# A change to a kernel

A Trainium2 kernel in raw Bass. Each change is traced through the code before it is run; then its result is given, and at the end why.

## The kernel

This version passes the check below. Parts that the changes do not touch are left out, as marked.

~~~python
from contextlib import ExitStack
import numpy as np
import concourse.bass as bass
from concourse import mybir
F32 = mybir.dt.float32
I32 = mybir.dt.int32
BF16 = mybir.dt.bfloat16
U16 = mybir.dt.uint16
ALU = mybir.AluOpType
ACT = mybir.ActivationFunctionType
N = 6250
E = 100000
D = 160
BN = 123
NB = 51
NPAD = BN * NB
LAST = N - (NB - 1) * BN
EC = 782
EPAD = 128 * EC
NOKEY = NPAD - 1
G = 4
GE = 128 * G
NG = 252
ROWS = EPAD + GE
RA, RB = 36, 72
CHA, CHB = 34, 16
NCHA = EC // CHA
SB0, SB1 = 102, 144
SBU = (2, 0, 2, 0)
NT0 = 49
SLOOP = NT0 * sum(SBU)
assert SB0 + 2 * SLOOP + 2 * SB1 == EC and EC % CHA == 0
BLK, LAG = 4, 10
ND2, KT2 = 13, 3
NBK = -(-NB // BLK)
def chunks(c0, n):
    return [(c, min(CHB, c0 + n - c)) for c in range(c0, c0 + n, CHB)]
BCH = [chunks(0, SB0), chunks(SB0 + SLOOP, SB1), chunks(SB0 + 2 * SLOOP + SB1, SB1)]
BL0 = [SB0, SB0 + SLOOP + SB1]
MAGIC = 12582912.0
C_S, C_X = float(np.sin(np.pi / 8)), float(np.cos(np.pi / 8))
R3 = float(np.sqrt(3.0))
LAYERS = [
# ... lines 44 to 48 left out
YC, SRCC, LOCC = 30, 34, 35
SHC, DSTC, LOCB, POSC = 64, 69, 70, 71
_INS = [
# ... lines 52 to 60 left out
def program(nc, A, out):
    ctx = ExitStack()
    with ctx:
        def sb(name, shape, dt=F32):
            return ctx.enter_context(nc.sbuf_tensor(name, shape, dt))
        def sem(name):
            return ctx.enter_context(nc.semaphore(name))
        TA = nc.dram_tensor("TA", (ROWS, RA), F32).ap()
        TB = nc.dram_tensor("TB", (ROWS, RB), F32).ap()
        PB = nc.dram_tensor("PB", (EPAD, RB - 64), F32).ap()
        HT = nc.dram_tensor("HT", (NPAD, D), F32).ap()
        SC = nc.dram_tensor("SC", (NPAD, 192), F32).ap()
        X = sb("X", [BN, NB, D])
        ACC = sb("ACC", [128, NB * 4 * BN])
        WK = sb("WK", [128, 11736])
        NP = WK[:, 8704:11736]
        PS = ctx.enter_context(nc.psum_tensor("PS", [128, 4096], F32))
        ident = sb("ident", [128, 128])
# ... lines 79 to 81 left out
        SA, SCC = sb("SA", [BN, NB]), sb("SCC", [BN, NB])
        STT = sb("STT", [BN, NB, 6])
        MV = sb("MV", [BN, NB, 2])
        VE, RS, NM = sb("VE", [BN, NB]), sb("RS", [BN, NB]), sb("NM", [BN, NB])
        ANG, KK, SN, CS = sb("ANG", [BN, NB]), sb("KK", [BN, NB]), sb("SN", [BN, NB]), sb("CS", [BN, NB])
        TI = [sb("TIA", [64, 256], I32), sb("TIB", [64, 256], I32)]
        BKO = [sb("BKOA", [128, 256]), sb("BKOB", [128, 256])]
        NIF = sb("NIF", [1, 1])
        NI = [sb("NIA", [1, 1], I32), sb("NIB", [1, 1], I32)]
        FLG = sb("FLG", [1, 1], I32)
        WS = [sb("WS0", [64, 128]), sb("WS1", [128, 128]), sb("WS2", [64, 160]), sb("WS3", [64, 128])]
        KV = [sb("KV0", [96, 192]), sb("KV1", [96, 2, 192]), sb("KV2", [96, 192]), sb("KV3", [96, 192])]
        F1 = [sb(f"F1_{l}", [p["kf"], p["hid"]]) for l, p in enumerate(LAYERS)]
        F2 = [sb(f"F2_{l}", [p["hid"], p["wn"]]) for l, p in enumerate(LAYERS)]
        OS = [ACC[0:96, 24000 + o:24000 + o + n] for o, n in ((0, 64), (64, 128), (192, 96), (288, 64))]
        OV = [ACC[0:p, 24352 + o:24352 + o + n] for o, n, p in ((0, 32, 96), (32, 64, 96), (96, 32, 128), (128, 32, 96))]
        OS[1], OV[1] = (t.rearrange("p (a n) -> p a n", a=2) for t in (OS[1], OV[1]))
        WO = [sb(f"WO{l}", [p["ch"], p["nch"], (160, 320, 192, 160)[l]]) for l, p in enumerate(LAYERS)]
        L3W = sb("L3W", [96, 1])
        ZERO = sb("ZERO", [128, 1])
        RSC = sb("RSC", [128, 2])
        def wk(a, n, p=128):
            return WK[0:p, a:a + n]
# ... lines 105 to 110 left out
        PX = ACC[:, 0:EC * (RB - 64)].rearrange("p (c f) -> p c f", f=RB - 64)
# ... lines 112 to 114 left out
        kf, bq, cum, pos = (ACC[:, tb0 + i * EC:tb0 + (i + 1) * EC] for i in range(4))
        bb = ACC[:, tb0 + 4 * EC:tb0 + 4 * EC + 391].bitcast(BF16)
        z16 = ACC[:, tb0 + 4 * EC + 391:tb0 + 4 * EC + 782].bitcast(BF16)
        LT, ONE = NP[:, 0:128], NP[:, 128:256]
        CNT, INC, OFF = (NP[:, 256 + i * NB:256 + (i + 1) * NB] for i in range(3))
        CF = NP[:, 410:411]
        GI, CMP, BASF = NP[:, 640:896], NP[0:NB, 896:1152], NP[:, 1152:1408]
        GRP, DD, DDB, NGF = NP[0:NB, 411:412], NP[0:NB, 412:413], NP[0:NB, 1408:1536], NP[0:1, 413:414]
        ICC = NP[0:NB, 414:415]
        at = 0
        def take(n, p=128):
            nonlocal at
            v = WK[0:p, at:at + n]
            at += n
            return v
        TT = [take(G * RB) for _ in range(4)]
        GB = [take(G * D).rearrange("p (t f) -> p t f", t=G) for _ in range(2)]
        ET = [take(GE) for _ in range(2)]
        HH = [take(GE) for _ in range(2)]
        OH = [take(G * BN).rearrange("p (t f) -> p t f", t=G) for _ in range(2)]
        MS = [take(G * 480) for _ in range(2)]
# ... lines 136 to 138 left out
        tt_ = [take(G * 64).rearrange("p (t f) -> p t f", t=G) for _ in range(1)] * 2
        tp = [take(G * 96).rearrange("p (t c f) -> p t c f", t=G, c=3) for _ in range(1)] * 2
        tw = take(G * 160).rearrange("p (t c f) -> p t c f", t=G, c=5)
        tx = take(G * 96).rearrange("p (t c f) -> p t c f", t=G, c=3)
        assert at <= 11736, at
        SL = [tw.rearrange("p t c f -> p (t c f)")[:, i * 2 * RB:(i + 1) * 2 * RB] for i in range(4)]
        stageM = [WK[:, 5464 + i * CHB * RB:5464 + (i + 1) * CHB * RB] for i in range(2)]
        h = [NP[0:BN, i * 160:(i + 1) * 160] for i in range(4)]
        hT = [NP[:, 640 + i * 384:1024 + i * 384].rearrange("p (a n) -> p a n", a=3) for i in range(2)]
        EV = [NP[0:BN, 1408 + i * 352:1760 + i * 352] for i in range(2)]
        SK = [NP[0:BN, 2112 + i * 192:2304 + i * 192] for i in range(2)]
        OUTB = WK[0:BN, 0:NB * D].rearrange("p (j d) -> p j d", j=NB)
        SB = 10
        SK3 = [WK[0:BN, NB * D + i * SB * D:NB * D + (i + 1) * SB * D].rearrange("p (j d) -> p j d", j=SB) for i in range(2)]
        OO = [WK[0:BN, 2432 + i * 192:2624 + i * 192] for i in range(2)]
        SG = [WK[0:BN, 2816 + i * 96:2912 + i * 96] for i in range(2)]
        FP = [WK[0:BN, 3008 + i * 160:3168 + i * 160] for i in range(2)]
        hz = [WK[0:BN, 3328 + i * 320:3648 + i * 320] for i in range(2)]
        RW = [NP[0:96, 1856 + i * 96:1952 + i * 96] for i in range(4)]
        RWT = [NP[0:96, 2368 + i * 96:2464 + i * 96] for i in range(4)]
        RW3s, RW3v = NP[0:96, 2880:2944], NP[0:96, 2944:2976]
        def bank(i, n=512, p=128):
            return PS[0:p, i * 512:i * 512 + n]
        psW = [PS[:, i * 1024:(i + 1) * 1024].rearrange("p (t f) -> p t f", t=G) for i in range(2)]
        psH, psT = bank(4), bank(5)
        psA = [bank(6), bank(7)]
        psN = [bank(0), bank(1)]
        psO = [bank(i) for i in (2, 3, 0, 1)]
        psC = [bank(4), bank(5)]
# ... lines 168 to 170 left out
        s_d, s_a, s_p = sem("s_d"), sem("s_a"), sem("s_p")
# ... lines 172 to 181 left out
        s_h, s_tp, s_ht, s_po, s_ev, s_xn = (sem(n) for n in ("s_h", "s_tp", "s_ht", "s_po", "s_ev", "s_xn"))
        s_hd = [[sem(f"s_hd{l}{i}") for i in range(2)] for l in range(4)]
        s_oo, s_xo, s_wz, s_wo, s_pa, s_ox, s_tl = (sem(n) for n in ("s_oo", "s_xo", "s_wz", "s_wo", "s_pa", "s_ox", "s_tl"))
# ... lines 185 to 190 left out
        class Edge:
            def __init__(self, l):
                self.L = [sem(f"e{l}_L{i}") for i in range(4)]
                self.G = [sem(f"e{l}_G{i}") for i in range(2)]
                self.T, self.E, self.F1, self.S, self.F2, self.M, self.A, self.V, self.D, self.N = (
                    sem(f"e{l}_{n}") for n in ("T", "E", "F1", "S", "F2", "M", "A", "V", "D", "N"))
        EG = [Edge(l) for l in range(4)]
        block = ctx.enter_context(nc.Block())
        NKEYS = 2
        loads = []
        def kron(l, a, col, W):
            t = KV[l][:, a, :] if l == 1 else KV[l][:, :]
            for c in range(3):
                loads.append((t[32 * c:32 * c + 32, col + 32 * c:col + 32 * c + 32], W))
# ... lines 205 to 227 left out
        places = []
# ... lines 229 to 241 left out
        def ended(lo, t):
            j = t - 1 if lo == 2 else t
            return j // BLK if 0 <= j < NB and (j % BLK == BLK - 1 or j == NB - 1) else None
        def htile(l, j):
            return slice(j * BN, (j + 1) * BN)
        @block.sync
        def _(eng):
# ... lines 249 to 265 left out
            for c in range(0, EC, CHA):
                if k >= 2:
                    eng.wait_ge(s_free, k - 1)
                eng.dma_start(stage[k % 2][:, 0:CHA * RA], v[:, c * RA:(c + CHA) * RA]).then_inc(s_stg[k % 2], 16)
                k += 1
            eng.wait_ge(s_tb, 1)
            eng.dma_start(PB.rearrange("(p c) f -> p (c f)", p=128), ACC[:, 0:EC * (RB - 64)]).then_inc(s_px, 16)
            eng.wait_ge(s_px, 16)
            ev = A["eb"].rearrange("(p c) f -> p c f", p=128)
            pv = PB.rearrange("(p c) f -> p c f", p=128)
            def rows_b(t, c, m, sm):
                st = t[:, 0:m * RB].rearrange("p (c f) -> p c f", f=RB)
                eng.dma_start(st[:, :, 0:64], ev[:, c:c + m, :] if isinstance(c, int) else ev[:, bass.ds(c, m), :])\
                   .then_inc(sm, 16)
                eng.dma_start(st[:, :, 64:RB], pv[:, c:c + m, :] if isinstance(c, int) else pv[:, bass.ds(c, m), :])\
                   .then_inc(sm, 16)
# ... lines 282 to 287 left out
            for d, o in places:
                eng.dma_start(d, o).then_inc(s_wo, 16)
            def put(j):
                eng.wait_ge(s_xo, NB * 3 + j + 1)
                r = BN if j < NB - 1 else LAST
                eng.dma_start(out[j * BN:j * BN + r, :], X[0:r, j, :]).then_inc(s_out, 16)
            for l, p in enumerate(LAYERS):
                e, b = EG[l], 0 if p["t"] == "A" else 1
                R, T = (RA, TA) if b == 0 else (RB, TB)
# ... lines 297 to 303 left out
                n = eng.value_load(NI[b][0:1, 0:1], min_val=NT0 + 1, max_val=NG // 4 - 1)
                def load(i, u):
                    eng.wait_ge(e.M, i * 4 + (u + 1))
                    if l == 2:
                        eng.wait_ge(e.N, i * 4 + (u + 1))
                    r = eng.value_load(TI[b][32:33, bass.ds(i * 4 + (u + 1), 1)], min_val=0, max_val=EPAD)
                    eng.dma_start(TT[u][:, 0:G * R], T[bass.ds(r, GE), :].rearrange("(p t) f -> p (t f)", t=G))\
                       .then_inc(e.L[u], 16)
                if l < 2:
                    def slot(i, u):
                        if not isinstance(i, int) or l:
                            eng.wait_ge(s_bs[u], i * (16 * SBU[u]) + 16 * SBU[u] * NT0 * l)
                            eng.sem_inc(s_sp, 1)
                        rows_b(SL[u], i * sum(SBU) + (BL0[l] + sum(SBU[:u])), SBU[u], s_bl[u])
                    for u in range(4):
                        load(0, u)
                    eng.wait_ge(s_xn, NB * (l + 1))
                    for i in range(2):
                        eng.wait_ge(s_hd[l][i], 16 * (NB - NB // 2 if i == 0 else NB // 2))
                    for u in (0, 2):
                        slot(0, u)
# ... lines 325 to 387 left out
            def fill(st, sl):
                eng.tensor_copy(st[:, :, SRCC:SRCC + 1].bitcast(I32), keyB[:, sl].unsqueeze(2)).then_inc(s_prep, 1)
                eng.tensor_scalar(st[:, :, LOCC:LOCC + 1], keyA[:, sl].unsqueeze(2), 1.0, None, ALU.add).then_inc(s_prep, 1)
            def place(T, ps, st, sm):
                for q in range(st.shape[1]):
                    eng.indirect_dma_start(out=T[:, :], out_offset=bass.IndirectOffsetOnAxis(ap=ps(q), axis=0),
                                           in_=st[:, q, :], in_offset=None).then_inc(sm, 16)
# ... lines 395 to 456 left out
                def gather(i, u):
                    idx = TT[u][:, 0:G * R].rearrange("p (t f) -> p t f", t=G)
                    eng.wait_ge(e.L[u], i * 16 + 16)
                    eng.wait_ge(e.M, i * 4 + (u + 3))
                    eng.sem_inc(s_go, 1)
                    for t in range(G):
                        eng.indirect_dma_start(
                            out=GB[u % 2][:, t, :], out_offset=None, in_=HT[:, :],
                            in_offset=bass.IndirectOffsetOnAxis(ap=idx[:, t, vc:vc + 1].bitcast(I32), axis=0))\
                           .then_inc(e.G[u % 2], 16)
                def scatter(i, u):
                    r = SBU[u]
                    st = SL[u][:, 0:r * RB].rearrange("p (c f) -> p c f", f=RB)
                    eng.wait_ge(s_bl[u], i * 32 + (32 * NT0 * l + 32))
                    eng.sem_inc(s_go, 1)
                    place(TB, lambda q: st[:, q, POSC:POSC + 1].bitcast(I32), st, s_bs[u])
# ... lines 473 to 482 left out
        def _(eng):
# ... lines 484 to 508 left out
            def phase(lo, ln):
# ... lines 510 to 564 left out
                if lo is not None:
                    eng.wait_ge(s_wo, 16 * len(places))
                if lo == 3:
                    for j in range(NB):
# ... lines 569 to 583 left out
            for l, p in enumerate(LAYERS):
# ... lines 585 to 588 left out
                R = RA if b == 0 else RB
                eng.wait_ge(s_xn, base + NB)
                eng.wait_ge(s_ev, base + NB)
                eng.wait_ge(s_bk, NKEYS)
                n = eng.value_load(NI[b][0:1, 0:1], min_val=NT0 + 1, max_val=NG // 4 - 1)
                def edge_t(i, u, d):
                    u2, c = (u + d) % 4, (u + d) // 4
                    ef = TT[u2][:, 0:G * R].rearrange("p (t f) -> p t f", t=G)
                    eng.wait_ge(e.L[u2], i * 16 + (16 * c + 16))
                    if not (isinstance(i, int) and i * 4 + u + d == 0):
                        eng.wait_ge(e.E, i * 4 + (u + d))
                    eng.sem_inc(s_pe, 1)
                    for t in range(G):
                        m = eng.transpose(psT[0:kf_, t * 128:(t + 1) * 128], ef[:, t, p["c0"]:p["c0"] + kf_], ident[:, :])
                    m.then_inc(e.T, 1)
                def edge_f1(i, u, d):
                    q = (u + d) % 2
                    eng.wait_ge(e.E, i * 4 + (u + d + 1))
                    if not (isinstance(i, int) and i * 4 + u + d == 0):
                        eng.wait_ge(e.S, i * 4 + (u + d))
                    eng.sem_inc(s_pe, 1)
                    eng.matmul(psH[0:hid, :], F1[l][:, :], ET[q][0:kf_, :], start=True, stop=True).then_inc(e.F1, 1)
                def edge_f2(i, u, d):
                    q = (u + d) % 2
                    eng.wait_ge(e.S, i * 4 + (u + d + 1))
                    eng.wait_ge(e.M, i * 4 + (u + d + 3))
                    for t in range(G):
                        m = eng.matmul(psW[q][:, t, 0:wn], HH[q][0:hid, t * 128:(t + 1) * 128], F2[l][:, :],
                                       start=True, stop=True)
                    m.then_inc(e.F2, 1)
                def edge_a(i, u):
                    q = u % 2
                    ms = MS[q][:, 0:G * nm].rearrange("p (t f) -> p t f", t=G)
                    eng.wait_ge(e.M, i * 4 + (u + 5))
                    if l == 2:
                        eng.wait_ge(e.N, i * 4 + (u + 5))
                    eng.wait_ge(e.V, i * 4 + (u + 1))
                    for k in range(nch):
                        for t in range(G):
                            m = eng.matmul(psA[q][0:ch, k * BN:(k + 1) * BN], ms[:, t, k * ch:(k + 1) * ch], OH[q][:, t, :],
                                           start=(t == 0), stop=(t == G - 1))
                    m.then_inc(e.A, 1)
                edge_t(0, 0, 0)
                edge_t(0, 0, 1)
                edge_t(0, 0, 2)
                edge_f1(0, 0, 0)
                edge_f1(0, 0, 1)
                edge_f2(0, 0, 0)
                eng.wait_ge(s_az, l + 1)
                eng.matmul(psA[1][0:ch, 0:nch * BN], ACC[0:1, 0:ch], ACC[0:1, 0:nch * BN], start=True, stop=True).then_inc(e.A, 1)
                with eng.Fori(0, n) as i:
                    for u in range(4):
# ... lines 641 to 644 left out
                eng.wait_ge(e.T, n * 4 + 3)
                eng.wait_ge(e.F1, n * 4 + 2)
                eng.wait_ge(e.F2, n * 4 + 1)
                eng.wait_ge(e.E, n * 4 + (2 if l == 2 else 3))
                eng.wait_ge(e.S, n * 4 + 2)
                eng.wait_ge(s_le, l + 1)
                phase(l, l + 1 if l < 3 else None)
        @block.scalar
        def _(eng):
            own = 0
            eng.wait_ge(s_sq, 1)
            eng.activation(bq, bq, ACT.Sqrt, scale=1.0 / 3.0).then_inc(s_sqd, 1)
            def phase(lo, ln):
                def root(k):
                    eng.wait_ge(s_ve, ln * NBK + k + 1)
                    sl = slice(k * BLK, min(NB, (k + 1) * BLK))
                    eng.activation(VE[:, sl], VE[:, sl], ACT.Sqrt).then_inc(s_sd, 1)
# ... lines 662 to 674 left out
                def evac(j):
                    base = ln * NB
                    eng.wait_ge(s_po, base + j + 1)
                    if j >= 2:
                        eng.wait_ge(s_hd[ln][j % 2], (32 if ln >= 2 else 16) * (j // 2))
                    if base + j >= 2:
                        eng.wait_ge(s_xn, base + j - 1)
                    w = 352 if ln == 2 else 320
                    eng.activation(EV[j % 2][:, 0:w], nR[j % 2][0:BN, 0:w], ACT.Copy,
                                   scale=Z1[:, j:j + 1] if ln in (0, 3) else 1.0).then_inc(s_ev, 1)
                def store(j):
                    eng.wait_ge(s_ev, ln * NB + j + 1)
                    eng.dma_start(HT[htile(ln, j), :], EV[j % 2][:, 0:160]).then_inc(s_hd[ln][j % 2], 16)
                    if ln >= 2:
                        k = 192 if ln == 2 else 160
                        eng.dma_start(SC[htile(ln, j), 0:k], EV[j % 2][:, 160:160 + k]).then_inc(s_hd[ln][j % 2], 16)
                def gate(j):
                    eng.wait_ge(s_o, j + 1)
                    if j >= 2:
                        eng.wait_ge(s_xo, 2 * NB + j - 1)
                    eng.activation(SG[j % 2], OO[j % 2][:, 0:96], ACT.Sigmoid).then_inc(s_sg, 1)
                def clear(j):
                    if j == 0:
                        eng.wait_ge(s_wz, 5)
                        if lo == 1:
                            a = NB * LAYERS[1]["nch"] * BN
                            eng.activation(ACC[:, a:], ZERO[:, :].to_broadcast([128, NB * BN]), ACT.Copy)
                    eng.wait_ge(s_oo, lo * NB + j + 1)
                    m = LAYERS[lo]["nch"] * BN
                    x = eng.activation(ACC[:, j * m:(j + 1) * m], ZERO[:, :].to_broadcast([128, m]), ACT.Copy)
                    if j == NB - 1:
                        x.then_inc(s_az, 1)
                def spare(j):
                    eng.wait_ge(s_oo, lo * NB + j + 1)
                    eng.activation(OUTB[:, j, :], psO[j % 4][0:BN, 0:160], ACT.Copy).then_inc(s_ox, 1)
# ... lines 710 to 736 left out
            for l, p in enumerate(LAYERS):
# ... lines 738 to 742 left out
                def edge_e(i, u, d):
                    eng.wait_ge(e.T, i * 4 + (u + d + 1))
                    if not (isinstance(i, int) and i * 4 + u + d < 2):
                        eng.wait_ge(e.F1, i * 4 + (u + d - 1))
                    eng.activation(ET[(u + d) % 2][0:kf_, :], psT[0:kf_, :], ACT.Copy).then_inc(e.E, 1)
                def edge_s(i, u, d):
                    eng.wait_ge(e.F1, i * 4 + (u + d + 1))
                    if not (isinstance(i, int) and i * 4 + u + d < 2):
                        eng.wait_ge(e.F2, i * 4 + (u + d - 1))
                    eng.activation(HH[(u + d) % 2][0:hid, :], psH[0:hid, :], p["fn"], scale=p["scale"]).then_inc(e.S, 1)
                if l == 2:
                    eng.sem_inc(e.N, 4)
                edge_e(0, 0, 0)
                edge_e(0, 0, 1)
                if l != 2:
                    edge_e(0, 0, 2)
                edge_s(0, 0, 0)
                edge_s(0, 0, 1)
                def edge_n(i, u):
                    q = u % 2
                    tb = TT[u][:, 0:G * RB].rearrange("p (t f) -> p t f", t=G)
                    m4 = MS[q][:, 0:G * 480].rearrange("p (t f) -> p t f", t=G)
                    eng.wait_ge(e.D, i * (4 * ND2) + (u * ND2 + KT2))
                    for t in range(G):
                        for c in range(3):
                            m = eng.activation(m4[:, t, 96 + 128 * c:160 + 128 * c], tt_[q][:, t, :], ACT.Copy,
                                               scale=tb[:, t, SHC + c:SHC + c + 1])
                    m.then_inc(e.N, 1)
                with eng.Fori(0, n) as i:
                    for u in range(4):
                        if l == 2:
                            edge_n(i, u)
                            edge_e(i, u, 2)
                            edge_s(i, u, 2)
                        else:
                            edge_s(i, u, 2)
                            edge_e(i, u, 3)
                eng.wait_ge(s_le, l + 1)
                phase(l, l + 1 if l < 3 else None)
        @block.vector
        def _(eng):
            own = 0
            def v(ins):
                nonlocal own
                own += 1
                ins.then_inc(s_d, 1)
                return own
            def w_(k=None):
                eng.wait_ge(s_d, own if k is None else k)
            eng.wait_ge(s_key, 32)
            eng.wait_ge(s_nx, 16)
            v(eng.memset(z16, 0.0))
            def rank(ps, b, sm):
                k = 0
                v_ = 0
                for q in range(NB):
                    t = (cum, kf)[q % 2]
                    eng.tensor_tensor_scan(t, masks[:, q, :], z16, OFF[:, q:q + 1], ALU.add, ALU.add).then_inc(sm, 1)
                    v_ += 1
                    eng.wait_ge(sm, v_)
                    eng.copy_predicated(pos, masks[:, q, :].bitcast(U16), t).then_inc(sm, 1)
                    v_ += 1
                eng.wait_ge(sm, v_)
                eng.tensor_copy(ps, pos).then_inc(s_pos, 1)
# ... lines 807 to 888 left out
            eng.sem_inc(s_tb, 1)
            eng.wait_ge(s_w, 16 * len(loads))
            eng.wait_ge(s_g, 12)
            r32 = float(1 / np.sqrt(32.0))
            r96 = float(1 / np.sqrt(96.0))
            def mul(t, c):
                v(eng.tensor_scalar(t, t, float(c), None, ALU.mult))
# ... lines 896 to 918 left out
            eng.wait_ge(s_x, 64)
            v(eng.tensor_tensor(SA[:, :], Z1, Z3[:, :], ALU.mult))
            v(eng.tensor_tensor(SCC[:, :], Z2, Z3[:, :], ALU.mult))
            w_()
            eng.sem_inc(s_ws, 1)
            def phase(lo, ln):
                if ln is not None:
# ... lines 926 to 928 left out
                def stats(k):
                    js = range(k * BLK, min(NB, (k + 1) * BLK))
                    sl = slice(js[0], js[-1] + 1)
                    if lo is not None:
                        eng.wait_ge(s_xo, lo * NB + js[-1] + 1)
                    for j in js:
                        v(eng.bn_stats(STT[:, j, :], X[:, j, :]))
                    w_()
                    for j in js:
                        v(eng.bn_aggr(MV[:, j, :], STT[:, j, :]))
                    w_()
                    eng.tensor_scalar(VE[:, sl], MV[:, sl, 1], 1e-5, None, ALU.add).then_inc(s_ve, 1)
                def norm(k):
                    sl = slice(k * BLK, min(NB, (k + 1) * BLK))
                    eng.wait_ge(s_sd, ln * NBK + k + 1)
                    v(eng.reciprocal(RS[:, sl], VE[:, sl]))
                    w_()
                    eng.scalar_tensor_tensor(out=NM[:, sl], in0=MV[:, sl, 0], scalar=-1.0, in1=RS[:, sl],
                                             op0=ALU.mult, op1=ALU.mult).then_inc(s_st, 1)
                def hscale(j):
                    eng.wait_ge(s_h, NB + j + 1)
                    if j >= 2:
                        eng.wait_ge(s_tp, NB + j - 1)
                    for c0, m in ((0, 64), (64, 96)):
                        o = hz[j % 2][:, 2 * c0:2 * c0 + 2 * m].rearrange("p (a f) -> p a f", a=2)
                        x = eng.tensor_tensor(o, h[j % 4][:, c0:c0 + m].unsqueeze(1).to_broadcast([BN, 2, m]),
                                              ZZ[:, :, j:j + 1].to_broadcast([BN, 2, m]), ALU.mult)
                    x.then_inc(s_hz, 1)
                def hcopy(j):
                    base = ln * NB
                    eng.wait_ge(s_tp, base + j + 1)
                    if base + j >= 2:
                        eng.wait_ge(s_po, base + j - 1)
                    t, o = hT[j % 2], nT[j % 2].rearrange("p (a n) -> p a n", a=4)
                    r, a = (128, 3) if ln == 1 else (64, 2)
                    eng.tensor_copy(t[0:r, 0, 0:BN], o[0:r, 0, 0:BN])
                    eng.tensor_copy(t[0:96, 1:a, 0:BN], o[0:96, 1:a, 0:BN]).then_inc(s_ht, 1)
                def xnode(j):
                    eng.wait_ge(s_ev, ln * NB + j + 1)
                    if ln < 2:
                        eng.tensor_tensor(X[:, j, :], X[:, j, :], EV[j % 2][:, 160:320], ALU.add).then_inc(s_xn, 1)
                    else:
                        eng.sem_inc(s_xn, 1)
# ... lines 972 to 996 left out
                def fin2(j):
                    eng.wait_ge(s_sg, j + 1)
                    o, s, f = OO[j % 2], SG[j % 2], FP[j % 2]
                    v(eng.tensor_tensor(f[:, 0:64], o[:, 0:64], s[:, 0:64], ALU.mult))
                    v(eng.tensor_tensor(f[:, 64:160].rearrange("p (c w) -> p c w", c=3),
                                        o[:, 96:192].rearrange("p (c w) -> p c w", c=3),
                                        s[:, 64:96].unsqueeze(1).to_broadcast([BN, 3, 32]), ALU.mult))
                    w_()
                    eng.tensor_tensor(X[:, j, :], X[:, j, :], f, ALU.add).then_inc(s_xo, 1)
# ... lines 1006 to 1057 left out
            for l, p in enumerate(LAYERS):
# ... lines 1059 to 1062 left out
                R = RA if b == 0 else RB
# ... lines 1064 to 1066 left out
                n = eng.value_load(NI[b][0:1, 0:1], min_val=NT0 + 1, max_val=NG // 4 - 1)
                ch, na = p["ch"], p["nch"] * BN
                acc = ACC[0:ch, 0:NB * na].rearrange("p (j f) -> p j f", j=NB)
                ND = 10 if l != 2 else ND2
                def bucket(i, u):
                    return eng.value_load(TI[b][0:1, bass.ds(i * 4 + u, 1)], min_val=0, max_val=NB - 1)
                def add(i, u, q, j):
                    eng.wait_ge(e.A, i * 4 + (u + 2))
                    eng.tensor_tensor(acc[:, bass.ds(j, 1), :], acc[:, bass.ds(j, 1), :],
                                      psA[q][0:ch, 0:na].unsqueeze(1), ALU.add).then_inc(e.V, 1)
                with eng.Fori(0, n) as i:
                    for u in range(4):
# ... lines 1079 to 1084 left out
                        W = psW[q]
                        done = 0
                        def op(ins):
                            nonlocal done
                            ins.then_inc(e.D, 1)
                            done += 1
                            return done
                        def need(k):
                            eng.wait_ge(e.D, i * (4 * ND) + (u * ND + k))
                        y1 = tb[:, :, yc + 1:yc + 4] if l != 2 else tb[:, :, yc:yc + 3]
                        y1b = y1.unsqueeze(3)
# ... lines 1096 to 1101 left out
                        eng.wait_ge(e.G[q], i * 128 + (u // 2 * 64 + 64))
                        if l != 2:
                            y0 = tb[:, :, yc:yc + 1]
                            need(1)
                            kp = op(eng.tensor_tensor(tp[q], e1, y1b.to_broadcast([128, G, 3, 32]), ALU.mult))
                            ky = op(eng.tensor_tensor(ty[q], e0, y0.to_broadcast([128, G, 64]), ALU.mult))
                            eng.wait_ge(e.F2, i * 4 + (u + 1))
                            kt = op(eng.tensor_tensor(tt_[q], W[:, :, 64:128], e0, ALU.mult))
                            ku = op(eng.tensor_tensor(tu[q], W[:, :, 128:160], y0.to_broadcast([128, G, 32]), ALU.mult))
                            j = bucket(i, u)
                            need(kp)
                            kq = op(eng.tensor_tensor(tq[q], tp[q][:, :, 0, :], tp[q][:, :, 1, :], ALU.add))
                            need(ky)
                            op(eng.tensor_tensor(m4[:, :, 0:64], W[:, :, 0:64], ty[q], ALU.mult))
                            need(kq)
                            kr = op(eng.tensor_tensor(tq[q], tq[q], tp[q][:, :, 2, :], ALU.add))
                            need(kt)
                            op(eng.tensor_tensor(mv[:, :, :, 0:64], tt_[q].unsqueeze(2).to_broadcast([128, G, 3, 64]),
                                                 y1b.to_broadcast([128, G, 3, 64]), ALU.mult))
                            need(kr)
                            op(eng.tensor_tensor(m4[:, :, 64:96], W[:, :, 160:192], tq[q], ALU.mult))
                            need(ku)
                            op(eng.engine_nop()) if False else None
                            eng.tensor_tensor(mv[:, :, :, 64:96], tu[q].unsqueeze(2).to_broadcast([128, G, 3, 32]),
                                              e1, ALU.mult).then_inc(e.M, 1)
                        else:
                            need(1)
                            kp = op(eng.tensor_tensor(tp[q], e1, y1b.to_broadcast([128, G, 3, 32]), ALU.mult))
                            eng.wait_ge(e.F2, i * 4 + (u + 1))
                            eng.wait_ge(e.N, i * 4 + (u + 4))
                            kt = op(eng.tensor_tensor(tt_[q], W[:, :, 64:128], e0, ALU.mult))
                            assert kt == KT2
                            kw = op(eng.tensor_tensor(tw[:, :, 0:3, :], e1,
                                                      W[:, :, 192:224].unsqueeze(2).to_broadcast([128, G, 3, 32]), ALU.mult))
                            op(eng.tensor_tensor(m4[:, :, 0:64], W[:, :, 0:64], e0, ALU.mult))
# ... lines 1137 to 1162 left out
                eng.wait_ge(e.V, n * 4 + 1)
                eng.wait_ge(e.F1, n * 4 + 2)
                eng.wait_ge(e.F2, n * 4 + 1)
                eng.wait_ge(e.T, n * 4 + 3)
                if l < 2:
# ... lines 1168 to 1173 left out
def kernel(**inputs):
# ... lines 1175 to 1179 left out
    def rows(t, n):
        return _np.concatenate([t, _np.zeros((n - t.shape[0],) + t.shape[1:], t.dtype)])
    def key(t):
        return _np.concatenate([t, _np.full((EPAD - E,), NOKEY, t.dtype)])
# ... lines 1184 to 1197 left out
    for name in _INS:
        t = host[name]
        arrays[f"in_{name}"] = t
        args[name] = nc.dram_tensor(f"in_{name}", t.shape, _mybir.dt.from_np(t.dtype), kind="ExternalInput").ap()
    o = nc.dram_tensor("out_0", (N, D), _mybir.dt.float32, kind="ExternalOutput").ap()
# ... lines 1203 to 1208 left out
~~~

## The check

Each version is built for the chip and then run in the instruction-level simulator with its race detector on. The run must end, and the outputs must be finite and agree with the reference within bounds. A version can fail by a data race, a semaphore race, a deadlock, NaN or inf, wrong values, a read of memory that it has not written, or a refusal by the build. The simulator fills memory that was never written with NaN and refuses most reads of bytes that still belong to an earlier tile.

## Change 1, to the kernel above

~~~diff
--- before.py
+++ after.py
@@ -31,7 +31,7 @@
 SLOOP = NT0 * sum(SBU)
 assert SB0 + 2 * SLOOP + 2 * SB1 == EC and EC % CHA == 0
 BLK, LAG = 4, 10
-ND2, KT2 = 13, 3
+ND, KT = 13, 3
 NBK = -(-NB // BLK)
 def chunks(c0, n):
     return [(c, min(CHB, c0 + n - c)) for c in range(c0, c0 + n, CHB)]
@@ -92,6 +92,14 @@
         WS = [sb("WS0", [64, 128]), sb("WS1", [128, 128]), sb("WS2", [64, 160]), sb("WS3", [64, 128])]
         KV = [sb("KV0", [96, 192]), sb("KV1", [96, 2, 192]), sb("KV2", [96, 192]), sb("KV3", [96, 192])]
         F1 = [sb(f"F1_{l}", [p["kf"], p["hid"]]) for l, p in enumerate(LAYERS)]
+        FB = [sb(f"FB{l}", [6 * p["kf"], p["hid"]], BF16) if l != 2 else None for l, p in enumerate(LAYERS)]
+        at3 = {0: (24512, 24662), 1: (24762, 24912), 3: (23860, 25012)}
+        FP3, FR = {}, {}
+        for l, (a3, ar) in at3.items():
+            nf, hid = LAYERS[l]["kf"], LAYERS[l]["hid"]
+            FP3[l] = [ACC[0:nf, a3 + i * hid // 2:a3 + (i + 1) * hid // 2].bitcast(BF16) for i in range(3)]
+            FR[l] = ACC[0:nf, ar:ar + hid]
+        identb = sb("identb", [128, 128], BF16)
         F2 = [sb(f"F2_{l}", [p["hid"], p["wn"]]) for l, p in enumerate(LAYERS)]
         OS = [ACC[0:96, 24000 + o:24000 + o + n] for o, n in ((0, 64), (64, 128), (192, 96), (288, 64))]
         OV = [ACC[0:p, 24352 + o:24352 + o + n] for o, n, p in ((0, 32, 96), (32, 64, 96), (96, 32, 128), (128, 32, 96))]
@@ -141,7 +149,10 @@
         tw = take(G * 160).rearrange("p (t c f) -> p t c f", t=G, c=5)
         tx = take(G * 96).rearrange("p (t c f) -> p t c f", t=G, c=3)
         assert at <= 11736, at
-        SL = [tw.rearrange("p t c f -> p (t c f)")[:, i * 2 * RB:(i + 1) * 2 * RB] for i in range(4)]
+        twf = tw.rearrange("p t c f -> p (t c f)")
+        XS = [twf[:, i * 144:(i + 1) * 144].bitcast(BF16).rearrange("p (t f) -> p t f", t=G) for i in range(4)]
+        XR = twf[:, 576:624].rearrange("p (t f) -> p t f", t=G)
+        SL = [tx.rearrange("p t c f -> p (t c f)")[:, u * RB:(u + 2) * RB] for u in range(4)]
         stageM = [WK[:, 5464 + i * CHB * RB:5464 + (i + 1) * CHB * RB] for i in range(2)]
         h = [NP[0:BN, i * 160:(i + 1) * 160] for i in range(4)]
         hT = [NP[:, 640 + i * 384:1024 + i * 384].rearrange("p (a n) -> p a n", a=3) for i in range(2)]
@@ -161,6 +172,7 @@
             return PS[0:p, i * 512:i * 512 + n]
         psW = [PS[:, i * 1024:(i + 1) * 1024].rearrange("p (t f) -> p t f", t=G) for i in range(2)]
         psH, psT = bank(4), bank(5)
+        psTb = bank(5).bitcast(BF16)
         psA = [bank(6), bank(7)]
         psN = [bank(0), bank(1)]
         psO = [bank(i) for i in (2, 3, 0, 1)]
@@ -192,8 +204,8 @@
             def __init__(self, l):
                 self.L = [sem(f"e{l}_L{i}") for i in range(4)]
                 self.G = [sem(f"e{l}_G{i}") for i in range(2)]
-                self.T, self.E, self.F1, self.S, self.F2, self.M, self.A, self.V, self.D, self.N = (
-                    sem(f"e{l}_{n}") for n in ("T", "E", "F1", "S", "F2", "M", "A", "V", "D", "N"))
+                self.T, self.E, self.F1, self.S, self.F2, self.M, self.A, self.V, self.D, self.N, self.X = (
+                    sem(f"e{l}_{n}") for n in ("T", "E", "F1", "S", "F2", "M", "A", "V", "D", "N", "X"))
         EG = [Edge(l) for l in range(4)]
         block = ctx.enter_context(nc.Block())
         NKEYS = 2
@@ -242,6 +254,10 @@
         def ended(lo, t):
             j = t - 1 if lo == 2 else t
             return j // BLK if 0 <= j < NB and (j % BLK == BLK - 1 or j == NB - 1) else None
+        for l in (0, 1, 3):
+            nf = LAYERS[l]["kf"]
+            for i, k in enumerate((0, 1, 2, 0, 1, 0)):
+                places.append((FB[l][nf * i:nf * (i + 1), :], FP3[l][k]))
         def htile(l, j):
             return slice(j * BN, (j + 1) * BN)
         @block.sync
@@ -304,8 +320,7 @@
                 n = eng.value_load(NI[b][0:1, 0:1], min_val=NT0 + 1, max_val=NG // 4 - 1)
                 def load(i, u):
                     eng.wait_ge(e.M, i * 4 + (u + 1))
-                    if l == 2:
-                        eng.wait_ge(e.N, i * 4 + (u + 1))
+                    eng.wait_ge(e.N, i * 4 + (u + 1))
                     r = eng.value_load(TI[b][32:33, bass.ds(i * 4 + (u + 1), 1)], min_val=0, max_val=EPAD)
                     eng.dma_start(TT[u][:, 0:G * R], T[bass.ds(r, GE), :].rearrange("(p t) f -> p (t f)", t=G))\
                        .then_inc(e.L[u], 16)
@@ -597,8 +612,16 @@
                     eng.wait_ge(e.L[u2], i * 16 + (16 * c + 16))
                     if not (isinstance(i, int) and i * 4 + u + d == 0):
                         eng.wait_ge(e.E, i * 4 + (u + d))
+                    if l != 2:
+                        if d == 3:
+                            eng.wait_ge(e.D, i * (4 * ND) + (u + 1) * ND)
+                        else:
+                            eng.wait_ge(e.X, 1)
                     eng.sem_inc(s_pe, 1)
                     for t in range(G):
+                        if l != 2:
+                            m = eng.transpose(psTb[0:6 * kf_, t * 128:(t + 1) * 128], XS[u2][:, t, 0:6 * kf_], identb[:, :])
+                            continue
                         m = eng.transpose(psT[0:kf_, t * 128:(t + 1) * 128], ef[:, t, p["c0"]:p["c0"] + kf_], ident[:, :])
                     m.then_inc(e.T, 1)
                 def edge_f1(i, u, d):
@@ -607,7 +630,11 @@
                     if not (isinstance(i, int) and i * 4 + u + d == 0):
                         eng.wait_ge(e.S, i * 4 + (u + d))
                     eng.sem_inc(s_pe, 1)
-                    eng.matmul(psH[0:hid, :], F1[l][:, :], ET[q][0:kf_, :], start=True, stop=True).then_inc(e.F1, 1)
+                    if l != 2:
+                        m = eng.matmul(psH[0:hid, :], FB[l][:, :], ET[q].bitcast(BF16)[0:6 * kf_, 0:GE], start=True, stop=True)
+                    else:
+                        m = eng.matmul(psH[0:hid, :], F1[l][:, :], ET[q][0:kf_, :], start=True, stop=True)
+                    m.then_inc(e.F1, 1)
                 def edge_f2(i, u, d):
                     q = (u + d) % 2
                     eng.wait_ge(e.S, i * 4 + (u + d + 1))
@@ -620,14 +647,14 @@
                     q = u % 2
                     ms = MS[q][:, 0:G * nm].rearrange("p (t f) -> p t f", t=G)
                     eng.wait_ge(e.M, i * 4 + (u + 5))
-                    if l == 2:
-                        eng.wait_ge(e.N, i * 4 + (u + 5))
+                    eng.wait_ge(e.N, i * 4 + (u + 5))
                     eng.wait_ge(e.V, i * 4 + (u + 1))
                     for k in range(nch):
                         for t in range(G):
                             m = eng.matmul(psA[q][0:ch, k * BN:(k + 1) * BN], ms[:, t, k * ch:(k + 1) * ch], OH[q][:, t, :],
                                            start=(t == 0), stop=(t == G - 1))
                     m.then_inc(e.A, 1)
+                eng.wait_ge(s_wo, 16 * len(places))
                 edge_t(0, 0, 0)
                 edge_t(0, 0, 1)
                 edge_t(0, 0, 2)
@@ -645,7 +672,7 @@
                 eng.wait_ge(e.T, n * 4 + 3)
                 eng.wait_ge(e.F1, n * 4 + 2)
                 eng.wait_ge(e.F2, n * 4 + 1)
-                eng.wait_ge(e.E, n * 4 + (2 if l == 2 else 3))
+                eng.wait_ge(e.E, n * 4 + 2)
                 eng.wait_ge(e.S, n * 4 + 2)
                 eng.wait_ge(s_le, l + 1)
                 phase(l, l + 1 if l < 3 else None)
@@ -655,6 +682,8 @@
             eng.wait_ge(s_sq, 1)
             eng.activation(bq, bq, ACT.Sqrt, scale=1.0 / 3.0).then_inc(s_sqd, 1)
             def phase(lo, ln):
+                if ln is not None:
+                    eng.sem_inc(EG[ln].N, 4)
                 def root(k):
                     eng.wait_ge(s_ve, ln * NBK + k + 1)
                     sl = slice(k * BLK, min(NB, (k + 1) * BLK))
@@ -744,39 +773,36 @@
                     eng.wait_ge(e.T, i * 4 + (u + d + 1))
                     if not (isinstance(i, int) and i * 4 + u + d < 2):
                         eng.wait_ge(e.F1, i * 4 + (u + d - 1))
-                    eng.activation(ET[(u + d) % 2][0:kf_, :], psT[0:kf_, :], ACT.Copy).then_inc(e.E, 1)
+                    if l != 2:
+                        m = eng.activation(ET[(u + d) % 2].bitcast(BF16)[0:6 * kf_, 0:GE], psTb[0:6 * kf_, 0:GE], ACT.Copy)
+                    else:
+                        m = eng.activation(ET[(u + d) % 2][0:kf_, :], psT[0:kf_, :], ACT.Copy)
+                    m.then_inc(e.E, 1)
                 def edge_s(i, u, d):
                     eng.wait_ge(e.F1, i * 4 + (u + d + 1))
                     if not (isinstance(i, int) and i * 4 + u + d < 2):
                         eng.wait_ge(e.F2, i * 4 + (u + d - 1))
                     eng.activation(HH[(u + d) % 2][0:hid, :], psH[0:hid, :], p["fn"], scale=p["scale"]).then_inc(e.S, 1)
-                if l == 2:
-                    eng.sem_inc(e.N, 4)
                 edge_e(0, 0, 0)
                 edge_e(0, 0, 1)
-                if l != 2:
-                    edge_e(0, 0, 2)
                 edge_s(0, 0, 0)
                 edge_s(0, 0, 1)
                 def edge_n(i, u):
                     q = u % 2
-                    tb = TT[u][:, 0:G * RB].rearrange("p (t f) -> p t f", t=G)
-                    m4 = MS[q][:, 0:G * 480].rearrange("p (t f) -> p t f", t=G)
-                    eng.wait_ge(e.D, i * (4 * ND2) + (u * ND2 + KT2))
+                    R, y1 = (RB, SHC) if l == 2 else (RA, YC + 1)
+                    tb = TT[u][:, 0:G * R].rearrange("p (t f) -> p t f", t=G)
+                    m4 = MS[q][:, 0:G * (96 + 3 * vb)].rearrange("p (t f) -> p t f", t=G)
+                    eng.wait_ge(e.D, i * (4 * ND) + (u * ND + KT))
                     for t in range(G):
                         for c in range(3):
-                            m = eng.activation(m4[:, t, 96 + 128 * c:160 + 128 * c], tt_[q][:, t, :], ACT.Copy,
-                                               scale=tb[:, t, SHC + c:SHC + c + 1])
+                            m = eng.activation(m4[:, t, 96 + vb * c:160 + vb * c], tt_[q][:, t, :], ACT.Copy,
+                                               scale=tb[:, t, y1 + c:y1 + c + 1])
                     m.then_inc(e.N, 1)
                 with eng.Fori(0, n) as i:
                     for u in range(4):
-                        if l == 2:
-                            edge_n(i, u)
-                            edge_e(i, u, 2)
-                            edge_s(i, u, 2)
-                        else:
-                            edge_s(i, u, 2)
-                            edge_e(i, u, 3)
+                        edge_n(i, u)
+                        edge_e(i, u, 2)
+                        edge_s(i, u, 2)
                 eng.wait_ge(s_le, l + 1)
                 phase(l, l + 1 if l < 3 else None)
         @block.vector
@@ -919,6 +945,18 @@
             eng.wait_ge(s_x, 64)
             v(eng.tensor_tensor(SA[:, :], Z1, Z3[:, :], ALU.mult))
             v(eng.tensor_tensor(SCC[:, :], Z2, Z3[:, :], ALU.mult))
+            v(eng.tensor_copy(identb[:, :], ident[:, :]))
+            for l in (0, 1, 3):
+                v(eng.tensor_copy(FP3[l][0], F1[l][:, :]))
+            w_()
+            for l in (0, 1, 3):
+                v(eng.tensor_tensor(FR[l], F1[l][:, :], FP3[l][0], ALU.subtract))
+            w_()
+            for l in (0, 1, 3):
+                v(eng.tensor_copy(FP3[l][1], FR[l]))
+            w_()
+            for l in (0, 1, 3):
+                v(eng.tensor_tensor(FP3[l][2], FR[l], FP3[l][1], ALU.subtract))
             w_()
             eng.sem_inc(s_ws, 1)
             def phase(lo, ln):
@@ -1067,7 +1105,28 @@
                 n = eng.value_load(NI[b][0:1, 0:1], min_val=NT0 + 1, max_val=NG // 4 - 1)
                 ch, na = p["ch"], p["nch"] * BN
                 acc = ACC[0:ch, 0:NB * na].rearrange("p (j f) -> p j f", j=NB)
-                ND = 10 if l != 2 else ND2
+                def parts(u):
+                    c0, kf = p["c0"], p["kf"]
+                    ef = TT[u][:, 0:G * RA].rearrange("p (t f) -> p t f", t=G)[:, :, c0:c0 + kf]
+                    x, xr = XS[u], XR[:, :, 0:kf]
+                    hh = x[:, :, 0:3 * kf].rearrange("p t (a f) -> p t a f", a=3)
+                    mm = x[:, :, 3 * kf:5 * kf].rearrange("p t (a f) -> p t a f", a=2)
+                    return (lambda: eng.tensor_copy(hh, ef.unsqueeze(2).to_broadcast([128, G, 3, kf])),
+                            lambda: eng.tensor_tensor(xr, ef, x[:, :, 0:kf], ALU.subtract),
+                            (lambda: eng.tensor_copy(mm, xr.unsqueeze(2).to_broadcast([128, G, 2, kf])),
+                             lambda: eng.tensor_tensor(x[:, :, 5 * kf:6 * kf], xr, x[:, :, 3 * kf:4 * kf], ALU.subtract)))
+                if l != 2:
+                    eng.wait_ge(s_xn, NB * (l + 1))
+                    m = 32 if l >= 2 else 16
+                    eng.wait_ge(s_hd[l][0], m * (NB - NB // 2))
+                    eng.wait_ge(s_hd[l][1], m * (NB // 2))
+                    for u in range(3):
+                        eng.wait_ge(e.L[u], 16)
+                        x0, x1, x2 = parts(u)
+                        for x in (x0, x1) + x2:
+                            v(x())
+                            w_()
+                    eng.sem_inc(e.X, 1)
                 def bucket(i, u):
                     return eng.value_load(TI[b][0:1, bass.ds(i * 4 + u, 1)], min_val=0, max_val=NB - 1)
                 def add(i, u, q, j):
@@ -1102,11 +1161,15 @@
                         eng.wait_ge(e.G[q], i * 128 + (u // 2 * 64 + 64))
                         if l != 2:
                             y0 = tb[:, :, yc:yc + 1]
+                            u3 = (u + 3) % 4
+                            x0, x1, x2 = parts(u3)
                             need(1)
                             kp = op(eng.tensor_tensor(tp[q], e1, y1b.to_broadcast([128, G, 3, 32]), ALU.mult))
+                            eng.wait_ge(e.F2, i * 4 + (u + 1))
+                            eng.wait_ge(e.N, i * 4 + (u + 4))
+                            kt = op(eng.tensor_tensor(tt_[q], W[:, :, 64:128], e0, ALU.mult))
+                            assert kt == KT
                             ky = op(eng.tensor_tensor(ty[q], e0, y0.to_broadcast([128, G, 64]), ALU.mult))
-                            eng.wait_ge(e.F2, i * 4 + (u + 1))
-                            kt = op(eng.tensor_tensor(tt_[q], W[:, :, 64:128], e0, ALU.mult))
                             ku = op(eng.tensor_tensor(tu[q], W[:, :, 128:160], y0.to_broadcast([128, G, 32]), ALU.mult))
                             j = bucket(i, u)
                             need(kp)
@@ -1115,22 +1178,26 @@
                             op(eng.tensor_tensor(m4[:, :, 0:64], W[:, :, 0:64], ty[q], ALU.mult))
                             need(kq)
                             kr = op(eng.tensor_tensor(tq[q], tq[q], tp[q][:, :, 2, :], ALU.add))
-                            need(kt)
-                            op(eng.tensor_tensor(mv[:, :, :, 0:64], tt_[q].unsqueeze(2).to_broadcast([128, G, 3, 64]),
-                                                 y1b.to_broadcast([128, G, 3, 64]), ALU.mult))
+                            eng.wait_ge(e.L[u3], i * 16 + (16 * ((u + 3) // 4) + 16))
+                            eng.wait_ge(e.T, i * 4 + (u + 1))
+                            k0 = op(x0())
                             need(kr)
                             op(eng.tensor_tensor(m4[:, :, 64:96], W[:, :, 160:192], tq[q], ALU.mult))
-                            need(ku)
-                            op(eng.engine_nop()) if False else None
+                            need(k0)
+                            k1 = op(x1())
                             eng.tensor_tensor(mv[:, :, :, 64:96], tu[q].unsqueeze(2).to_broadcast([128, G, 3, 32]),
                                               e1, ALU.mult).then_inc(e.M, 1)
+                            need(k1)
+                            k2 = op(x2[0]())
+                            need(k2)
+                            op(x2[1]())
                         else:
                             need(1)
                             kp = op(eng.tensor_tensor(tp[q], e1, y1b.to_broadcast([128, G, 3, 32]), ALU.mult))
                             eng.wait_ge(e.F2, i * 4 + (u + 1))
                             eng.wait_ge(e.N, i * 4 + (u + 4))
                             kt = op(eng.tensor_tensor(tt_[q], W[:, :, 64:128], e0, ALU.mult))
-                            assert kt == KT2
+                            assert kt == KT
                             kw = op(eng.tensor_tensor(tw[:, :, 0:3, :], e1,
                                                       W[:, :, 192:224].unsqueeze(2).to_broadcast([128, G, 3, 32]), ALU.mult))
                             op(eng.tensor_tensor(m4[:, :, 0:64], W[:, :, 0:64], e0, ALU.mult))
~~~

### Trace

1. Hunks in order.
- `ND2, KT2` become `ND, KT = 13, 3` for all layers.
- New SBUF tensors `FB`, `identb`; new views `FP3`, `FR` in `ACC` columns 23860 to about 25112.
- `XS`, `XR` take `tw[0:624]`; `SL` moves to `tx`, `u*RB:(u+2)*RB`.
- `psTb`: bank 5 as bf16.
- New semaphore `e.X` per layer.
- 18 new `places` DMAs, `FP3` to `FB`, on `s_wo`.
- Sync `load` waits on `e.N` in all layers.
- PE: `edge_t` waits on `e.D` or `e.X` and transposes bf16; `edge_f1` uses `FB`; `edge_a` waits on `e.N`; new `s_wo` wait; final `e.E` wait is `n*4+2`.
- Scalar: `sem_inc(N, 4)` moves into `phase`; `edge_n` runs in all layers; the third `edge_e` of the prologue goes.
- Vector: weight split, `parts`, a prologue, a new loop body; `need(ku)` and `need(kt)` go.

2. Count of `e.D` per group. `need(1)` stands before `kp`, so one `op` lies in the lines left out. Then kp=2, kt=3 (`assert kt == KT` holds), ky=4, ku=5, kq=6, `m4[0:64]`=7, kr=8, k0=9, `m4[64:96]`=10, k1=11, k2=12, last=13, which equals `ND`. The old body gives 1, kp, ky, kt, ku, kq, m4, kr, mv, m4 = 10, the old `ND`, so the count of one hidden `op` is right.

3. Dropped `need(ku)`. Is `tu[q]` read too early by the `mv[..., 64:96]` product? `need(k0)` waits for D ≥ base+9 before `k1`, and the vector engine is the only incrementer shown, so ku=5 is complete. `xr`: written by k1, read after `need(k1)`; its rewrite in the next group follows that group's `need(1)`, which is base+14.

4. `e.N` values. `phase(l-1, l)` adds 4, so after scalar group g=4i+u, N = g+5. The call `phase(None, 0)` is in lines left out. Vector group g waits N ≥ g+4 before `kt` rewrites the single `tt_`: g=0 passes on 4, g=1 needs 5, the end of `edge_n(0)`. PE `edge_a` waits N ≥ g+5 and M ≥ g+5. Sync `load(i,u)` for group G waits N ≥ G+1, the end of `edge_n(G-4)`, which read `TT[u]` as scale. The WAR on `MS[q]` for `edge_n(g)` goes through D ≥ 13g+3, behind whatever `e.A` wait the vector makes in lines 1079 to 1084 or 1096 to 1101, left out.

5. `XS` against PE. Vector group g writes `XS[(g+3)%4]`, last read by transpose g-1. `wait_ge(e.T, i*4+(u+1))` means transposes 0..g are done. PE `edge_t` with d=3 waits D ≥ 52i+13(u+1), the last `op` of group g; g=0 gives 13, g=3 gives 52, g=4 gives 65. Groups 0..2 wait on `e.X ≥ 1`, raised after `w_()`. `XS` rows hold 288/4 = 72 bf16, so 6·kf ≤ 72 and `XR` holds 12 per t: kf ≤ 12.

6. `TT[u3]` read by `x0`, `x1`. The wait on `e.L[u3]` is 16i+16 for u=0 and 16i+32 for u=1..3, as in PE's old wait. The reload of that slot (group g+7) needs M ≥ g+8, the end of vector group g+3 (M = g+5 after group g), later than the read.

7. Deadlock question. Scalar order per trip: n(g), e(g+2), s(g+2). n(g) needs D ≥ 13g+3, which needs F2 ≥ g+1, from the prologue for g=0. PE prologue: T0, T1 (E ≥ 1), T2 (E ≥ 2), both from scalar's prologue; F1(0), F1(1), F2(0). Transpose g+3 needs E ≥ g+3 = e(g+2), after n(g), and D ≥ 13(g+1), which needs T ≥ g+1, L for g+3, and N ≥ g+4 = n(g-1). f1(g+2) needs e(g+2); f2(g+1) needs s(g+1) and M ≥ g+4. All these point to earlier trips or to group g's own chain, and layer 2 already ran this scalar order. At the end E = 2+4n, matching `n*4+2`; T = 3+4n. The PE loop order (641 to 644) is left out.

8. `SL` in `tx`. Only u=0, 2 have `SBU[u]`=2: `SL[0]` is 0:144, `SL[2]` is 144:288, disjoint, inside 384. Apart from the views laid over them, `tw` is printed in use only for layer 2 and the use of `tx` is not printed; slots run for l<2. Offsets from the end: if `at` = 11736, `tx` is 11352:11736 and `tw` 10712:11352, which is `NP[2008:2648]`, overlapping `EV[1]` (1760:2112), `SK`, `RW`, `RWT`. The vector prologue waits on `s_xn` and both `s_hd[l]` with the counts 26 and 25 times 16 or 32, matching `store`, before writing `XS`. Sync's `slot(0,u)` has the same waits. The exact `at` depends on lines 136 to 138.

9. `FP3`, `FR` placement. `OV` ends at 24352+160 = 24512, where `FP3[0]` starts; 150 columns for three parts means hid = 100; `FR[0]` 24662:24762, `FP3[1]` to 24912, `FR[1]` to 25012. `FP3[3]` is 23860:24010 at hid 100, which would overlap `OS[0]` at 24000; `FR[3]` from 25012 has only 25092−25012 = 80 columns in `ACC` (51·4·123 = 25092). So layer 3's hid is at most 80, giving `FP3[3]` an end at or below 23980, clear of `OS`. The value of hid is left out; hid 100 would give an out-of-range slice.

10. Order of the new `places`. Vector writes `FP3` after `s_w`, then `w_()` and `s_ws`. The wait before `for d, o in places` is in lines 282 to 287, left out. `OS`, `OV` are sources in the same region; what sync waits on for them is not printed. If that wait is not behind `s_ws`, the DMA reads unwritten `FP3`. The opposite hazard: `clear` zeroes `ACC` up to `NB*nch*BN` and at lo==1 `ACC[:, a:]`, both after phases that follow PE's `s_wo` wait through `s_oo`. The first zeroing for layer 0 is left out; whether it covers 23860 upward depends on `nch`. PE's new `wait_ge(s_wo, 16*len(places))` is the full count and closes the first read of `FB`.

11. `identb` is written before `s_ws`; PE reads it after `e.X`, raised later by the same engine after `w_()`.

12. Legality. The Trainium skill, "PSUM — Partial Sum Buffer", says a transpose writes its input dtype, and 2-byte elements land correctly when runs are even and word-aligned: 128 bf16 at t·256 bytes. ScalarE reads bf16 from PSUM legally. DMAs `FP3` to `FB` are bf16 to bf16, no cast. 72 partitions start at 0. Added space: 3·200 + 256 bytes, small against a total that cannot be formed. Semaphores grow by 4. Whether the builder objects to a bf16 result of `tensor_tensor` subtract is not shown; it is no accumulation.

13. Values. x parts are h,h,h,m,m,l; weight order (0,1,2,0,1,0) is h,m,l,h,m,h. Products hh, hm, hl, mh, mm, lh cover all terms to fp32 accuracy. `edge_n` writes `m4[96+vb*c : 160+vb*c]` with scale `YC+1+c`, the removed `mv[..., 0:64]` product; `vb` and `yc` for layers 1 and 3 are not printed, though `parts` using `RA` fits table A.

14. Weighing. No printed line gives a certain fault. The riskiest new access is the vector write of `XS[u3]` against PE's transposes, closed by `wait_ge(e.T, i*4+(u+1))` and `wait_ge(e.D, ...(u+1)*ND)`. Remaining risks lie in unprinted ordering of `places` and `ACC` use, then a build refusal. The forecast is a pass.

Verdict before the run: it passes the check (chance of passing: 57 in 100).

### Result

The version passed the check.

## Why change 1 passed

A near version failed with a data race:

~~~text
RaceCondition: Single-core race (core 0)
WRITE(WK) without proper synchronization with prior op READ(WK) which is DVE instruction #588, but this WRITE is only synchronized with DVE instructions through #587.
Prior Instruction I-13878 : DVE TensorTensor wait:S[s_ev]>=50 out=[dt.float32@X_set+7840:[[8160, 123], [1, 160]]] in=[dt.float32@X_set+7840:[[8160, 123], [1, 160]], dt.float32@WK_set+10624:[[11736, 123], [1, 160]]] op=AluOpType.add  update:S[s_xn]++1
Current Instruction I-13895 : DVE TensorCopy wait:S[e0_L0]>=16 out=[dt.bfloat16@WK_set+21424:[[23472, 128], [72, 4], [1, 36]]] in=[dt.float32@WK_set:[[11736, 128], [36, 4], [0, 3], [1, 12]]]  update:S[s_d]++1
~~~

From that version to this one:

~~~diff
--- before.py
+++ after.py
@@ -1117,4 +1117,5 @@
                              lambda: eng.tensor_tensor(x[:, :, 5 * kf:6 * kf], xr, x[:, :, 3 * kf:4 * kf], ALU.subtract)))
                 if l != 2:
+                    eng.wait_ge(s_xn, NB * (l + 1))
                     m = 32 if l >= 2 else 16
                     eng.wait_ge(s_hd[l][0], m * (NB - NB // 2))
~~~

The new `XS` views reuse `WK` columns that also hold `EV[1]`. `NP` starts at 8704, so `EV[1]` = `NP[1760:2112]` is `WK` 10464:10816. In the message the write starts at bf16 offset 21424, column 10712, the start of `XS[0]` (10712:10856), and covers 36 bf16 out of every 72: columns 10712:10730, 10748:10766, 10784:10802 and 10820:10838. The read starts at 10624 for 160 columns, 10624:10784: `EV[1][:, 160:320]` in `xnode`, for j = 49 (7840/160, `s_ev>=50`). They overlap on 10712:10730 and 10748:10766.

I-13895 is `x0` of `parts(0)` in the layer 0 vector prologue. Its other waits do not cover that read: `s_hd` counts the stores of `EV`, which for `ln < 2` read only `[:, 0:160]`, and `e.L[0]` counts a load. The rule comes from the message: the checker wants proper synchronization between a VectorE read and a later VectorE write of the same bytes. `eng.wait_ge(s_xn, NB * (l + 1))` waits for 51 in layer 0, and each `xnode` add raises `s_xn` on completion, so I-13878 is done.

Earlier, `SL` lay in these columns, and sync waited on the same `s_xn` count before `slot(0, u)`. The Trainium skill, "VectorE: DVE Perf Modes", measures stale data for a same-engine read after write; it does not say this of write after read. On a chip: not run.

The trace in hindsight. Step 8 decided it: it placed `tw` at 10712:11352, which the message's offset 21424 confirms, saw the overlap with `EV[1]`, and closed it with the `s_xn` and `s_hd` waits. It did not name `xnode` as the reader, and step 14 ranked the PE transposes as riskier. Two numbers are false, and neither bears on the result: step 1 ends the new views at about column 25112, past the 25092 columns of `ACC`, and step 12 counts 200 bytes for each `FB`, though step 9's bound of 80 on layer 3's `hid` gives `FB[3]` at most 160.

Steps 2, 4, 6, 7, 8, 9, 10, 12 and 13 rested on left-out lines. The simulator run settles these doubts: the 13 ops per group, `phase(None, 0)` raising `e.N`, layer 3's `hid` fitting `ACC`, the order of `places` after the weight split, and the build accepting the bf16 subtract.

To carry over. Readers on the same engine count too: here the checker flagged a VectorE write after a VectorE read.
